# A change to a kernel

A Trainium2 kernel in raw Bass. Each change is traced through the code before it is run; then its result is given, and at the end why.

## The inputs

The reference program's inputs, by name, type and shape:

~~~text
x: float32 [4, 512, 256]
ctx_1024: float32 [4, 512, 256]
fside_BxSxS2_0: float32 [4, 512, 512]
mask_BxSxS2_ik1: int32 [4, 512, 512]
L0_attn_a_param: float32 [256]
L0_attn_w_in: float32 [8, 32, 32]
L0_attn_w_a: float32 [8, 32, 32]
L0_xattn_in_proj_w: float32 [768, 256]
L0_xattn_in_proj_b: float32 [768]
L0_xattn_out_w: float32 [256, 256]
L0_xattn_out_b: float32 [256]
L0_ffn_W_fc: float32 [1024, 256]
L0_ffn_b_fc: float32 [1024]
L0_ffn_A_fc: float32 [16, 256]
L0_ffn_B_fc: float32 [1024, 16]
L0_ffn_W_proj: float32 [256, 1024]
L0_ffn_b_proj: float32 [256]
L0_ffn_A_proj: float32 [16, 1024]
L0_ffn_B_proj: float32 [256, 16]
L1_attn_in_proj_weight: float32 [768, 256]
L1_attn_in_proj_bias: float32 [768]
L1_attn_out_proj_weight: float32 [256, 256]
L1_attn_out_proj_bias: float32 [256]
L1_xattn_wq_k: float32 [256, 256]
L1_xattn_wq_b: float32 [256]
L1_xattn_wk_k: float32 [256, 256]
L1_xattn_wk_b: float32 [256]
L1_xattn_wv_k: float32 [256, 256]
L1_xattn_wv_b: float32 [256]
L1_xattn_wo_k: float32 [256, 256]
L1_xattn_wo_b: float32 [256]
L1_ffn_g1: float32 [256]
L1_ffn_Wq: float32 [256, 256]
L1_ffn_Wdkv: float32 [256, 128]
L1_ffn_Wuk: float32 [128, 256]
L1_ffn_Wuv: float32 [128, 256]
L1_ffn_Wo: float32 [256, 256]
L1_ffn_g2: float32 [256]
L1_ffn_gate_w: float32 [256, 8]
L1_ffn_w1: float32 [8, 256, 512]
L1_ffn_w2: float32 [8, 512, 256]
~~~

## The kernel

This version passes the check below. Parts that the changes do not touch are left out, as marked.

~~~python
import concourse.bass as bass
from concourse import mybir
from contextlib import ExitStack
F32 = mybir.dt.float32
BF16 = mybir.dt.bfloat16
I32 = mybir.dt.int32
ALU = mybir.AluOpType
ACT = mybir.ActivationFunctionType
AX = mybir.AxisListType
P = 128
NB, S, D = 4, 512, 256
H, HD = 16, 16
NT = S // P
NC = D // P
G, J = 4, 4
F = 1024
NF = F // P
R = 16
LAT = 128
NE, EH = 8, 512
NH = EH // P
BANK = 512
QSCALE = 0.25
LN_EPS, RMS_EPS = 1e-5, 1e-6
LORA_SCALING = 2.0
QMAX = 127.0
ROUND = 1.5 * 2.0 ** 23
NEG = -998244352.0
LOWEST = -3.0e38
RMAX = bass.bass_isa.ReduceOp.max
Q_PARTS = (0, 0, 1, 1, 0, 2)
K_PARTS = (0, 1, 0, 1, 2, 0)
ROWS = len(Q_PARTS) * HD
Q_SLOPE = ROWS
K_SLOPE = ROWS + 3
ALL_ROWS = ROWS + 9
CLAMPED = {h: (0 if h < 7 else 1 if h < 9 else 2, 3 if h % 2 == 0 else 2) for h in range(11)}
CLAMP_AT = {}
# ... lines 39 to 42 left out
CLAMP_COLS = _at
PACK = [
# ... lines 45 to 54 left out
PACK_COLS = _at
QKVO = 3 * NC * D + G * D
CONST = {"ident": 0, "tri_q": P, "tri_k": 2 * P}
CONST_COLS = 3 * P
WINDOW, ALIBI, MASKED, CAUSAL = range(4)
STEPS = {WINDOW: 1, ALIBI: NT, MASKED: NT, CAUSAL: NT}
KINDS = (WINDOW, ALIBI, MASKED, CAUSAL)
QUADS_BEFORE = {WINDOW: 0, ALIBI: G, MASKED: G * 5, CAUSAL: G * 9}
QUADS = G * 13
def corrections(h, q):
    first, n = CLAMPED.get(h, (NT, 0))
    return [(d, CLAMP_AT[h] + m * (S - first * P) + (d - first) * P) for d in range(first, q + 1) for m in range(n)]
def steps_of(kind):
    n, out = STEPS[kind], []
    ahead = [("S", g, s, pair) for g in range(G) for s in range(n) for pair in range(2)]
    waiting = []
    def scores(count):
        for _ in range(min(count, len(ahead))):
            out.append(ahead.pop(0))
            _, g, s, pair = out[-1]
            tick()
            if (s, pair) == (n - 1, 1):
                out.append(("P", g, 0, 0))
                waiting.append([M_AFTER[kind], ("M", g, 0, 0)])
    def tick():
        for entry in waiting:
            entry[0] -= 1
        while waiting and waiting[0][0] <= 0:
            out.append(waiting.pop(0)[1])
    scores(2 * n + LEAD[kind])
    for g in range(G):
        for s in range(n):
            for pair in range(2):
                while waiting and waiting[0][1][1] <= g:
                    out.append(waiting.pop(0)[1])
                out.append(("T", g, s, pair))
                tick()
                scores(1)
            if s > 0:
                out.append(("V", g, s - 1, 0))
            elif g > 0:
                out.append(("V", g - 1, n - 1, 0))
                out.append(("N", g - 1, 0, 0))
    return out + [("V", G - 1, n - 1, 0), ("N", G - 1, 0, 0)]
LEAD = {WINDOW: 2, ALIBI: 4, MASKED: 4, CAUSAL: 4}
M_AFTER = {WINDOW: 1, ALIBI: 2, MASKED: 2, CAUSAL: 2}
EXPERT_WORK = [("up", 0, 0)]
for _e in range(NE):
    EXPERT_WORK += [("up", _e, m) for m in range(1, NH)]
    EXPERT_WORK += [("up", _e + 1, 0)] if _e + 1 < NE else []
    EXPERT_WORK += [("down", _e, m) for m in range(NT // 2)]
ITEMS = len(EXPERT_WORK)
ITEM_AT = {w: k for k, w in enumerate(EXPERT_WORK)}
EH_SLOTS = NH + 1
EXPERT_BANKS = (6, 7)
TAIL_BANKS = (6, 7, 0, 1)
def fill_plan():
    plan, at = {}, 0
    def put(place, n):
        nonlocal at
        n = min(n, ITEMS - at)
        plan[place] = (at, at + n)
        at += n
# ... lines 118 to 120 left out
    for a, kind in enumerate(KINDS):
# ... lines 122 to 124 left out
        for k, (what, g, s, pair) in enumerate(steps):
# ... lines 126 to 133 left out
FILL = {"load": 2, "gates": 2, "norm": 1, "xt": 0, "project": 3,
        "after": {WINDOW: (("V", 0, 0),), ALIBI: (("V", 1, 0), ("V", 3, 0)), MASKED: (("V", 0, 0), ("V", 2, 0)), CAUSAL: (("V", 1, 0),)}}
PLAN, FINAL = fill_plan()
assert FINAL[0] in ("attend", "project") and FINAL[1] == 3, FINAL
CATCH_UP = {"load", FINAL} | {(what, a) for what in ("xt", "project") for a in range(len(KINDS))}
class Events:
    def __init__(self, ctx, nc, name, per_turn, once=0):
        self.sem = ctx.enter_context(nc.semaphore(name))
        self.per_turn, self.once, self.name = per_turn, once, name
    def at(self, turn, count):
        return turn * self.per_turn + (self.once + count)
    def prior(self, turn, count):
        return turn * self.per_turn + (self.once + count - self.per_turn)
class Steps:
    def __init__(self, counted):
        self.counted, self.count, self.turn = counted, 0, None
    def one(self):
        self.count += 1
        return 1
    def so_far(self):
        return self.count if self.turn is None else self.counted.at(self.turn, self.count)
    def begin(self, turn):
        if self.turn is None:
            assert self.count == self.counted.once, (self.counted.name, "once", self.count)
        self.count, self.turn = 0, turn
    def end(self):
        assert self.count == self.counted.per_turn, (self.counted.name, "per turn", self.count)
VECTOR_ONCE, VECTOR_TURN = 25, 177
ACT_ONCE, ACT_TURN = 3, 1
def decoder(nc, ins, out):
    ctx = ExitStack()
    with ctx:
        def sb(name, shape, dt=F32):
            return ctx.enter_context(nc.sbuf_tensor(name, shape, dt))
        def events(name, per_turn, once=0):
            return Events(ctx, nc, name, per_turn, once)
        pack = sb("pack", [P, PACK_COLS])
        const = sb("const", [P, CONST_COLS], BF16)
        x = sb("x", [P, NT, D])
        y = sb("y", [P, NT, D])
        xt = sb("xt", [P, NC, S])
        ct = sb("ct", [P, NC, S])
        qs = sb("qs", [P, H, S], BF16)
        ks = sb("ks", [P, H, S], BF16)
        va = sb("va", [P, NT, H, 32])
        ones = sb("ones", [P, 32])
        ot = sb("ot", [P, G, S])
        big = sb("big", [P, 4 * J * S])
        side = sb("side", [P, max(CLAMP_COLS // 2, 2 * NT * S + NT * S // 2)])
        wa = sb("wa", [P, 2, QKVO])
        w1 = sb("w1", [P, 2, NC, EH])
        w2 = sb("w2", [P, 2, NH, D])
        ht = sb("ht", [P, NC, S])
        eh = sb("eh", [P, EH_SLOTS, S])
        ys = sb("ys", [P, NT, D])
        mx = sb("mx", [P, G, NT, J])
        mr = sb("mr", [P, NT, J])
        mp = sb("mp", [P, G, NT, 3, J], BF16)
        mrow = sb("mrow", [3 * J, S], BF16)
        stats = sb("stats", [P, NT, 6])
# ... lines 194 to 206 left out
        ps = ctx.enter_context(nc.psum_tensor("ps", [P, 8 * BANK], F32))
        def bank(b, n=1):
            return ps[:, b * BANK:(b + n) * BANK]
        def attention_weights(a):
            at, out = wa[:, a % 2, :], []
            for n, c in enumerate((NC, NC, NC, G)):
                out.append(at[:, n * NC * D:(n * NC + c) * D].rearrange("p (c n) -> p c n", c=c))
            return out
        def w(name):
            at, n = PACK_AT[name]
            return pack[:, at:at + n]
        def w3(name, a):
            return w(name).rearrange("p (a n) -> p a n", a=a)
        def part(at, *dims):
            n = 1
            for d in dims:
                n *= d
            v = big[:, at:at + n]
            if len(dims) == 2:
                return v.rearrange("p (a b) -> p a b", a=dims[0])
            return v.rearrange("p (a b c) -> p a b c", a=dims[0], b=dims[1])
# ... lines 228 to 234 left out
            "p (o i c s) -> p o i c s", o=2, i=3, c=NC)
        hid = part(0, NF, S)
        prob = part(0, 4, J, S)
        rank = big[:, 7168:7168 + 2 * NT * NE * NE].rearrange("p (a n) -> p a n", a=2)
        qtmp = big[:, 0:2048]
        lora = big[0:R, 2048:2048 + 2 * (D + F)]
        clamp = side[:, 0:CLAMP_COLS // 2].bitcast(BF16)
        grp = side[:, 0:NT * S].rearrange("p (a s) -> p a s", a=NT)
        neg = side[:, NT * S:2 * NT * S].rearrange("p (a s) -> p a s", a=NT)
        negt = side[:, 2 * NT * S:2 * NT * S + NT * S // 2].bitcast(BF16).rearrange(
            "p (a s) -> p a s", a=NT)
        rinv = xt[:, 0, :]
        recip = y[:, 2:4, :].rearrange("p a n -> p (a n)")
        identf = w("ident")
        identb = const[:, CONST["ident"]:CONST["ident"] + P]
        tri_q = const[:, CONST["tri_q"]:CONST["tri_q"] + P]
        tri_k = const[:, CONST["tri_k"]:CONST["tri_k"] + P]
        s_w = events("weights_loaded", 0, 16)
        s_c = events("constants_loaded", 0, 16 * 5)
        s_set = events("buffers_set", 0, 4)
        s_amax = events("weight_max", 0, 2)
        s_amaxall = events("weight_max_everywhere", 0, 2)
        s_lora = events("lora_product", 0, 4)
        s_loraused = events("lora_used", 0, 4)
        s_sp = events("softplus_exp", 0, 2)
        s_prep = events("weights_prepared", 0, 1)
        s_x = events("inputs_loaded", 16 * 2)
        s_alibi = events("alibi_loaded", 16 * 2)
        s_side = events("group_and_mask_loaded", 16 * 3)
        s_vec = events("vector_steps", VECTOR_TURN, VECTOR_ONCE)
        s_act = events("scalar_steps", ACT_TURN, ACT_ONCE)
        s_gates = events("gates_ready", 1)
# ... lines 267 to 270 left out
        s_z = events("output_tile_ready", 6 * NT)
# ... lines 272 to 289 left out
        s_op = events("operands_loaded", 16 * 12 * 4)
        s_va = events("values_ready", 4)
        s_s = events("scores_ready", J * QUADS)
        s_max = events("maximum_taken", J * QUADS)
        s_mp = events("maximum_split", 4 * G)
        s_mt = events("maximum_transposed", 4 * G)
        s_mc = events("maximum_copied", 4 * G)
        s_md = events("maximum_in_operand", 16 * 4 * G)
        s_t = events("key_major_ready", J * QUADS)
        s_exp = events("exp_done", J * QUADS)
        s_pg = events("grouped_ready", 2 * G * NT)
        s_pv = events("values_summed", QUADS)
        s_o = events("heads_normalised", 4 * G)
        s_h = events("hidden_ready", NF)
        s_hc = events("hidden_done", NF)
        s_item = events("expert_product", ITEMS)
        s_th = events("expert_tanh", NE * NH)
        s_done = events("expert_item_done", ITEMS)
        s_router = events("router_ready", 1)
        s_dif = events("router_shifted", 1)
        s_rexp = events("router_exp", 1)
        s_w1 = [events(f"expert_up_{i}_loaded", 16 * NE // 2) for i in range(2)]
        s_w2 = [events(f"expert_down_{i}_loaded", 16 * NE // 2) for i in range(2)]
        s_wa = [events(f"attention_weights_{i}_loaded", 16 * 2) for i in range(2)]
        s_ss = events("squares_summed", 2)
        s_out = events("stored", 16)
        def quad(kind, g, s):
            return QUADS_BEFORE[kind] + g * STEPS[kind] + s
        block = ctx.enter_context(nc.Block())
        @block.sync
        def _(sp):
# ... lines 321 to 326 left out
            def weights_up(turn, e):
                sp.dma_start(w1[:, e % 2, :, :], ins["w1"][e]).then_inc(s_w1[e % 2].sem, 16)
            def weights_down(turn, e):
                sp.dma_start(w2[:, e % 2, :, :], ins["w2"][e]).then_inc(s_w2[e % 2].sem, 16)
            def expert_items(turn, first, end):
                for k in range(first, end):
                    what, e, m = EXPERT_WORK[k]
                    if what == "up" and m == NH - 1 and e + 2 < NE:
                        sp.wait_ge(s_item.sem, s_item.prior(turn, k + 1))
                        weights_up(turn, e + 2)
                    if what == "down" and m == NT // 2 - 1 and e + 2 < NE:
                        sp.wait_ge(s_item.sem, s_item.prior(turn, k + 1))
                        weights_down(turn, e + 2)
            def store(turn, place):
                sp.wait_ge(s_final.sem, s_final.prior(turn, NT))
                sp.dma_start(place, ys[:, :, :]).then_inc(s_out.sem, 16)
            def sequence(turn, filled):
                def one(name):
                    return ins[name][bass.ds(turn, 1)].rearrange("a p n m -> (a p) n m")
                def fill(place):
                    if filled:
                        expert_items(turn, *PLAN[place])
                        if place == FINAL:
                            store(turn, o_out)
                def weights(a):
                    sp.dma_start(wa[:, a % 2, :], ins["attention"][a]).then_inc(s_wa[a % 2].sem, 16)
                x_in, c_in = one("x"), one("c")
                if filled:
                    o_out = out[bass.ds(turn - 1, 1)].rearrange("a p n m -> (a p) n m")
                sp.dma_start(xt[:, :, :], x_in).then_inc(s_x.sem, 16)
                sp.dma_start(ct[:, :, :], c_in).then_inc(s_x.sem, 16)
                weights(0)
# ... lines 359 to 364 left out
                for a, kind in enumerate(KINDS):
                    if kind in (ALIBI, MASKED):
                        sp.wait_ge(s_z.sem, s_z.at(turn, NT * 2 * a))
                        weights(a + 1)
                    if kind == ALIBI:
                        sp.wait_ge(s_pv.sem, s_pv.at(turn, QUADS_BEFORE[ALIBI]))
                        sp.dma_start(qs[Q_SLOPE:Q_SLOPE + 3, :, :], ins["q_rows"]).then_inc(s_alibi.sem, 16)
                    if kind == MASKED:
                        sp.wait_ge(s_pv.sem, s_pv.at(turn, QUADS_BEFORE[MASKED]))
                        sp.dma_start(neg.bitcast(I32), m_in).then_inc(s_side.sem, 16)
                        sp.dma_start(grp.bitcast(I32), mt_in).then_inc(s_side.sem, 16)
# ... lines 376 to 379 left out
                            sp.wait_ge(s_p[i].sem, s_p[i].at(turn, 2 * a + o + 1))
                            for slot in range(6):
                                if slots[slot] == i:
                                    sp.dma_start(dst[slot * HD:(slot + 1) * HD, :, :], parts[:, o, i, :, :])\
                                      .then_inc(s_op.sem, 16)
                    at = Q_SLOPE + 6 if kind == ALIBI else ROWS
                    fill(("xt", a))
                    fill(("project", a))
                    for k, (what, g, s, half_) in enumerate(steps_of(kind)):
                        if what == "M":
                            sp.wait_ge(s_mc.sem, s_mc.at(turn, G * a + g + 1))
                            sp.dma_start(qs[at:at + 3, J * g:J * g + J, :], mrow[:, :]).then_inc(s_md.sem, 16)
                        fill(("attend", a, k))
                    fill(("norm", a))
                    if a == 0:
                        fill("ffn_norm")
                    if a == 2:
                        fill("rms")
                sp.wait_ge(s_xt.sem, s_xt.at(turn, 6))
                for e in range(2):
                    weights_up(turn, e)
                    weights_down(turn, e)
            sequence(0, False)
            with sp.Fori(1, NB) as turn:
                sequence(turn, True)
# ... lines 405 to 408 left out
        def _(pe):
            def product(dst, lhs_rhs):
                for i, (lhs, rhs) in enumerate(lhs_rhs):
                    ins_ = pe.matmul(dst, lhs, rhs, start=(i == 0), stop=(i == len(lhs_rhs) - 1))
                return ins_
# ... lines 414 to 446 left out
            def sequence(turn, filled):
                def fill(place):
                    if filled:
                        expert_items(turn, *PLAN[place], EXPERT_BANKS)
# ... lines 451 to 459 left out
                for t in range(NT):
                    for c in range(NC):
                        i = pe.transpose(ps[:, 4 * BANK + t * D + c * P:4 * BANK + t * D + (c + 1) * P],
                                         xt[:, c, t * P:(t + 1) * P], identf)
                    i.then_inc(s_z.sem, 1)
                fill("rg")
                def to_feature_major(n, norm, src):
                    for t in range(NT):
                        pe.wait_ge(s_norm.sem, s_norm.at(turn, NT * norm + t + 1))
                        for c in range(NC):
                            i = pe.transpose(ps[:, (2 + c) * BANK + t * P:(2 + c) * BANK + (t + 1) * P],
                                             src[:, t, c * P:(c + 1) * P], identf)
                    i.then_inc(s_xtp.sem, 1)
                    pe.wait_ge(s_xt.sem, s_xt.at(turn, n + 1))
# ... lines 474 to 486 left out
                def attend(a, kind):
# ... lines 488 to 493 left out
                    for k, (what, g, s, pair) in enumerate(steps_of(kind)):
# ... lines 495 to 551 left out
                                        width = S - d * P
                                        col = CLAMP_AT[h] + p * width
                                        i = pe.matmul(dst[:, (d + s) * P:S], identb, clamp[:, col:col + S - (d + s) * P],
                                                      start=False, stop=(m == len(fixed) - 1))
                                i.then_inc(s_t.sem, 1)
                                key += 1
                        elif what == "V":
                            q_ = quad(kind, g, s)
                            pe.wait_ge(s_exp.sem, s_exp.at(turn, J * (q_ + 1)))
                            if kind == MASKED:
                                pe.wait_ge(s_pg.sem, s_pg.at(turn, 2 * (NT * g + s + 1)))
                            if s == 0 and (a or g):
                                pe.wait_ge(s_o.sem, s_o.at(turn, G * a + g))
                            slot = q_ % 2 if kind == MASKED else q_ % 3
                            first, last = s == 0, s == STEPS[kind] - 1
                            if kind == WINDOW:
                                for q in range(NT):
                                    t = slice(q * P, (q + 1) * P)
                                    for n in range(J):
                                        i = pe.matmul(bank(3)[32 * n:32 * n + 32, t], va[:, q, J * g + n, :],
                                                      prob[:, slot, n, t], start=True, stop=True, tile_position=(0, 32 * n))
                            elif kind == MASKED:
                                for n in range(J):
                                    pe.matmul(bank(3)[32 * n:32 * n + 32, :], ones[:, :], prob[:, slot, n, :],
                                              start=first, stop=False, tile_position=(0, 32 * n), skip_group_check=True)
                                for n in range(J):
                                    i = pe.matmul(bank(3)[32 * n:32 * n + 16, :], va[:, s, J * g + n, 0:HD],
                                                  prob[:, 2 + slot, n, :], start=False, stop=last,
                                                  tile_position=(0, 32 * n), skip_group_check=True)
                            else:
                                lo = s * P if kind == CAUSAL else 0
                                for n in range(J):
                                    i = pe.matmul(bank(3)[32 * n:32 * n + 32, lo:S], va[:, s, J * g + n, :],
                                                  prob[:, slot, n, lo:S], start=first, stop=last, tile_position=(0, 32 * n))
                            i.then_inc(s_pv.sem, 1)
                    fill(("attend", a, k))
                def project_out(a):
                    wo = attention_weights(a)[3]
                    pe.wait_ge(s_o.sem, s_o.at(turn, G * (a + 1)))
                    for t in range(NT):
                        i = product(ps[:, 4 * BANK + t * D:4 * BANK + (t + 1) * D],
                                    [(ot[:, g, t * P:(t + 1) * P], wo[:, g, :]) for g in range(G)])
                        i.then_inc(s_z.sem, 1)
                    fill(("norm", a))
                to_feature_major(0, 0, x)
                fill(("xt", 0))
                project(0, xt, ct)
                fill(("project", 0))
                attend(0, WINDOW)
                project_out(0)
                to_feature_major(1, 1, x)
                fc, proj = w3("fc", NC), w3("proj", NF)
                for m in range(NF):
                    if m >= 4:
                        pe.wait_ge(s_hc.sem, s_hc.at(turn, m - 3))
# ... lines 607 to 609 left out
                for t in range(NT):
                    i = product(ps[:, 4 * BANK + t * D:4 * BANK + (t + 1) * D],
                                [(hid[:, m, t * P:(t + 1) * P], proj[:, m, :]) for m in range(NF)])
                    i.then_inc(s_z.sem, 1)
                fill("ffn_norm")
                to_feature_major(2, 2, x)
# ... lines 616 to 628 left out
                to_feature_major(4, 5, y)
                product(bank(0), [(w3("m_lat", NC)[:, n, :], xt[:, n, :]) for n in range(NC)]).then_inc(s_lat.sem, 1)
                pe.wait_ge(s_latc.sem, s_latc.at(turn, 1))
                lat = ct[:, 0:1, :]
# ... lines 633 to 647 left out
        def _(act):
# ... lines 649 to 651 left out
            act.wait_ge(s_act.sem, step.so_far())
            act.activation(small[:, 4:6], small[:, 2:4], ACT.Copy, bias=1.0).then_inc(s_act.sem, step.one())
            act.wait_ge(s_act.sem, step.so_far())
            act.activation(small[:, 6:8], small[:, 4:6], ACT.Ln).then_inc(s_act.sem, step.one())
            act.wait_ge(s_prep.sem, 1)
            def expert_items(turn, first, end, ring):
                for k in range(first, end):
                    what, e, m = EXPERT_WORK[k]
                    if what == "up":
                        act.wait_ge(s_item.sem, s_item.prior(turn, k + 1))
                        act.activation(eh[:, (NH * e + m) % EH_SLOTS, :], bank(ring[k % len(ring)]), ACT.Tanh, scale=0.5)\
                           .then_inc(s_th.sem, 1)
            def sequence(turn, filled):
                step.begin(turn)
                def fill(place):
                    if filled:
                        expert_items(turn, *PLAN[place], EXPERT_BANKS)
# ... lines 669 to 681 left out
                fill("rg")
                def copy_xt(n, dst=xt):
                    act.wait_ge(s_xtp.sem, s_xtp.at(turn, n + 1))
                    act.activation(dst[:, :, :].rearrange("p c s -> p (c s)"), bank(2, 2), ACT.Copy).then_inc(s_xt.sem, 1)
                def squares():
                    for t in range(NT):
                        i = act.activation(big[:, 6144 + t * D:6144 + (t + 1) * D], x[:, t, :], ACT.Square, accum_out=ve[:, t:t + 1])
                    return i
                def split(a, qb, kb):
                    for o, (b, scale) in enumerate(((qb, QSCALE), (kb, 1.0))):
                        act.wait_ge(s_proj.sem, s_proj.at(turn, 3 * a + o + 1))
                        for c in range(NC):
                            bias = b[:, c:c + 1] if b is not None else 0.0
                            i = act.activation(parts[:, o, 0, c, :], bank(2 * o + c), ACT.Identity, bias=bias, scale=scale)
                        i.then_inc(s_p[0].sem, 1)
                        for c in range(NC):
                            bias = b[:, c:c + 1] if b is not None else 0.0
                            i = act.activation(qk[:, o, c, :], bank(2 * o + c), ACT.Identity, bias=bias, scale=scale)
                        i.then_inc(s_f.sem, 1)
                def attend(a, kind):
                    key = J * QUADS_BEFORE[kind]
                    for k, (what, g, s, pair) in enumerate(steps_of(kind)):
                        if k:
                            fill(("attend", a, k - 1))
                        if what == "M":
                            act.wait_ge(s_mt.sem, s_mt.at(turn, G * a + g + 1))
                            if a or g:
                                act.wait_ge(s_md.sem, s_md.at(turn, 16 * (G * a + g)))
                            act.activation(mrow[:, :], bank(2)[0:3 * J, :].bitcast(BF16)[:, 0:S], ACT.Copy)\
                               .then_inc(s_mc.sem, 1)
                        elif what == "T":
                            q_ = quad(kind, g, s)
                            ring = 2 if kind == MASKED else 3
                            slot = q_ % ring
                            if pair == 0 and q_ - ring >= QUADS_BEFORE[kind]:
                                act.wait_ge(s_pv.sem, s_pv.at(turn, q_ - ring + 1))
                            lo = s * P if kind == CAUSAL else 0
                            for n in (2 * pair, 2 * pair + 1):
                                act.wait_ge(s_t.sem, s_t.at(turn, key + 1))
                                act.activation(prob[:, slot, n, lo:S], bank(4 + key % 2)[:, lo:S], ACT.Exp)\
                                   .then_inc(s_exp.sem, 1)
                                key += 1
                    fill(("attend", a, k))
# ... lines 725 to 751 left out
                act.wait_ge(s_lat.sem, s_lat.at(turn, 1))
                act.activation(ct[:, 0, :], bank(0), ACT.Copy).then_inc(s_latc.sem, 1)
                fill(("xt", 3))
                split(3, None, None)
# ... lines 756 to 759 left out
                squares().then_inc(s_ss.sem, 1)
                copy_xt(5, ht)
                act.wait_ge(s_dif.sem, s_dif.at(turn, 1))
                act.activation(logit[:, 2, :], logit[:, 1, :], ACT.Exp).then_inc(s_rexp.sem, 1)
                step.end()
            sequence(0, False)
            with act.Fori(1, NB) as turn:
                sequence(turn, True)
            expert_items(NB, 0, ITEMS, TAIL_BANKS)
        @block.gpsimd
        def _(pool):
            pool.memset(va[:, :, :, :].rearrange("p t h n -> p (t h n)"), 1.0).then_inc(s_set.sem, 1)
            pool.memset(ones[:, 0:HD], 0.0).then_inc(s_set.sem, 1)
            pool.memset(ones[:, HD:32], 1.0).then_inc(s_set.sem, 1)
            pool.memset(small[:, 14:15], 0.25).then_inc(s_set.sem, 1)
            for n in range(2):
                pool.wait_ge(s_amax.sem, n + 1)
                pool.partition_all_reduce(small[:, 20 + n:21 + n], small[:, 18 + n:19 + n], P, RMAX)\
                    .then_inc(s_amaxall.sem, 1)
            pool.wait_ge(s_c.sem, 16 * 5)
            def final_inverse_root(turn):
                pool.wait_ge(s_fvar.sem, s_fvar.prior(turn, 1))
                pool.tensor_tensor(frstd[:, :], fve[:, :], half[:, :], ALU.pow).then_inc(s_frstd.sem, 1)
            def sequence(turn, filled):
                def inverse_root(n):
                    pool.wait_ge(s_var.sem, s_var.at(turn, n + 1))
                    pool.tensor_tensor(rstd[:, :], ve[:, :], half[:, :], ALU.pow).then_inc(s_rstd.sem, 1)
                def add_bias(n, name):
                    pool.wait_ge(s_xtp.sem, s_xtp.at(turn, n + 1))
                    pool.tensor_tensor(x[:, :, :], x[:, :, :], w(name).rearrange("p (a n) -> p a n", a=1)
                                       .to_broadcast([P, NT, D]), ALU.add).then_inc(s_bias.sem, 1)
                for n, name in enumerate(("l0_ob", "proj_b", "l1_ob", "x_ob")):
                    inverse_root(n)
                    add_bias(n, name)
                inverse_root(4)
                inverse_root(5)
                if filled:
                    final_inverse_root(turn)
                inverse_root(6)
            sequence(0, False)
            with pool.Fori(1, NB) as turn:
                sequence(turn, True)
            final_inverse_root(NB)
        @block.vector
        def _(dve):
            step = Steps(s_vec)
            dve.wait_ge(s_w.sem, 16)
            dve.wait_ge(s_set.sem, 4)
            ap = w("a_param")
            dve.tensor_scalar(small[:, 0:2], ap, -1.0, None, ALU.mult).then_inc(s_vec.sem, step.one())
            dve.wait_ge(s_vec.sem, step.so_far())
            dve.tensor_tensor(small[:, 0:2], small[:, 0:2], ap, ALU.max).then_inc(s_sp.sem, 1)
            for name, at in (("l0_qb", 8), ("l1_qb", 10), ("x_qb", 16)):
                dve.tensor_scalar(small[:, at:at + 2], w(name), QSCALE, None, ALU.mult).then_inc(s_vec.sem, step.one())
            for n, name in enumerate(("fc", "proj")):
                dve.tensor_reduce(small[:, 18 + n:19 + n], w(name), AX.X, ALU.max, apply_absolute_value=True)\
                   .then_inc(s_amax.sem, 1)
            scale, inv = small[:, 20:22], small[:, 22:24]
            dve.wait_ge(s_amaxall.sem, 2)
            dve.tensor_scalar(scale, scale, 1.0 / QMAX, None, ALU.mult).then_inc(s_vec.sem, step.one())
            dve.wait_ge(s_vec.sem, step.so_far())
            dve.reciprocal(inv, scale).then_inc(s_vec.sem, step.one())
            dve.wait_ge(s_vec.sem, step.so_far())
            for n, name in enumerate(("fc", "proj")):
                wt = w(name)
                dve.tensor_scalar(qtmp, wt, inv[:, n:n + 1], ROUND, ALU.mult, ALU.add).then_inc(s_vec.sem, step.one())
                dve.wait_ge(s_vec.sem, step.so_far())
                dve.tensor_scalar(qtmp, qtmp, -ROUND, QMAX, ALU.add, ALU.min).then_inc(s_vec.sem, step.one())
                dve.wait_ge(s_vec.sem, step.so_far())
                dve.tensor_scalar(qtmp, qtmp, -QMAX - 1.0, scale[:, n:n + 1], ALU.max, ALU.mult).then_inc(s_vec.sem, step.one())
                dve.wait_ge(s_vec.sem, step.so_far())
                dve.tensor_tensor(qtmp, qtmp, wt, ALU.subtract).then_inc(s_vec.sem, step.one())
# ... lines 832 to 834 left out
                dve.wait_ge(s_lora.sem, n + 1)
                dve.scalar_tensor_tensor(wt, bank(4 * n, 4), LORA_SCALING, wt, ALU.mult, ALU.add).then_inc(s_vec.sem, step.one())
            dve.wait_ge(s_act.sem, ACT_ONCE)
            e_, u_, l_ = small[:, 2:4], small[:, 4:6], small[:, 6:8]
            dve.tensor_scalar(u_, u_, -1.0, 1e-30, ALU.add, ALU.add).then_inc(s_vec.sem, step.one())
            dve.tensor_scalar(l_, l_, 1e-30, None, ALU.add).then_inc(s_vec.sem, step.one())
            dve.wait_ge(s_vec.sem, step.so_far())
            dve.reciprocal(u_, u_).then_inc(s_vec.sem, step.one())
            dve.wait_ge(s_vec.sem, step.so_far())
            dve.tensor_tensor(l_, l_, u_, ALU.mult).then_inc(s_vec.sem, step.one())
            dve.wait_ge(s_vec.sem, step.so_far())
            dve.tensor_tensor(l_, l_, e_, ALU.mult).then_inc(s_vec.sem, step.one())
            dve.tensor_scalar(small[:, 12:14], ap, 0.0, None, ALU.max).then_inc(s_vec.sem, step.one())
            dve.wait_ge(s_vec.sem, step.so_far())
            dve.tensor_tensor(l_, l_, small[:, 12:14], ALU.add).then_inc(s_vec.sem, step.one())
            dve.wait_ge(s_vec.sem, step.so_far())
            dve.tensor_scalar(small[:, 12:14], l_, -4.0, None, ALU.mult).then_inc(s_prep.sem, 1)
            carried = []
            def carry():
                dve.memset(spare[:, len(carried):len(carried) + 1], 0.0)
                carried.append(0)
            def expert_item(turn, k, ring):
                what, e, m = EXPERT_WORK[k]
                src = bank(ring[k % len(ring)])
                if what == "up":
                    slot = eh[:, (NH * e + m) % EH_SLOTS, :]
                    dve.wait_ge(s_th.sem, s_th.prior(turn, NH * e + m + 1))
                    dve.scalar_tensor_tensor(slot, slot, 1.0, src, ALU.add, ALU.mult).then_inc(s_done.sem, 1)
                else:
                    dve.wait_ge(s_item.sem, s_item.prior(turn, k + 1))
# ... lines 865 to 870 left out
            def final_norm(turn):
# ... lines 872 to 881 left out
                for t in range(NT):
                    dve.tensor_scalar(ys[:, t, :], ys[:, t, :], fmv[:, t, 0:1], frstd[:, t:t + 1],
                                      ALU.subtract, ALU.mult).then_inc(s_final.sem, 1)
            def sequence(turn, filled):
                step.begin(turn)
                carried.clear()
                todo = list(range(ITEMS))
                def fill(place):
                    if not filled:
                        return
                    first, end = PLAN[place]
                    while todo and todo[0] < (end if place in CATCH_UP else first):
                        expert_item(turn, todo.pop(0), EXPERT_BANKS)
                    if place == FINAL:
                        final_norm(turn)
                fill("load")
                def z(t):
                    return ps[:, 4 * BANK + t * D:4 * BANK + (t + 1) * D]
                dve.wait_ge(s_decay.sem, s_decay.at(turn, 1))
                dve.tensor_tensor(stp, dec, dec, ALU.mult).then_inc(s_vec.sem, step.one())
                dve.wait_ge(s_vec.sem, step.so_far())
                dve.tensor_scalar(stp, stp, 1.0, None, ALU.min).then_inc(s_sq.sem, 1)
                dve.scalar_tensor_tensor(gx, tg[:, 0, :, :], 1.0, xt[:, :, :], ALU.add, ALU.mult).then_inc(s_vec.sem, step.one())
                dve.wait_ge(s_vec.sem, step.so_far())
                dve.wait_ge(s_mult.sem, s_mult.at(turn, 1))
# ... lines 907 to 910 left out
                dve.wait_ge(s_vec.sem, step.so_far())
                dve.tensor_tensor(xt[:, :, :], xt[:, :, :], st, ALU.add).then_inc(s_rg.sem, 1)
                fill("gates")
                def moments(n, src):
# ... lines 915 to 923 left out
                    for t in range(NT):
                        dve.tensor_scalar(x[:, t, :], src(t), mv[:, t, 0:1], rstd[:, t:t + 1],
                                          ALU.subtract, ALU.mult).then_inc(s_norm.sem, 1)
                def layer_norm(n, zi):
                    for t in range(NT):
                        if t % 2 == 0:
                            dve.wait_ge(s_z.sem, s_z.at(turn, NT * zi + t + 2))
                        if zi and t == 0:
                            dve.wait_ge(s_bias.sem, s_bias.at(turn, zi))
                        if zi:
                            dve.tensor_tensor(y[:, t, :], z(t), x[:, t, :], ALU.add).then_inc(s_vec.sem, step.one())
                    if zi:
                        dve.wait_ge(s_vec.sem, step.so_far())
                    moments(n, (lambda t: y[:, t, :]) if zi else z)
                def rms_norm(n, k, gain):
                    dve.wait_ge(s_ss.sem, s_ss.at(turn, k + 1))
                    dve.tensor_scalar(ve[:, :], ve[:, :], 1.0 / D, RMS_EPS, ALU.mult, ALU.add).then_inc(s_var.sem, 1)
                    dve.wait_ge(s_rstd.sem, s_rstd.at(turn, n + 1))
                    for t in range(NT):
                        dve.scalar_tensor_tensor(y[:, t, :], x[:, t, :], rstd[:, t:t + 1], w(gain), ALU.mult, ALU.mult)\
                           .then_inc(s_norm.sem, 1)
# ... lines 945 to 964 left out
                def attend(a, kind):
                    score = J * QUADS_BEFORE[kind]
                    for k, (what, g, s, pair) in enumerate(steps_of(kind)):
# ... lines 968 to 985 left out
                        elif what == "P":
                            m, p3 = mx[:, g, :, :], mp[:, g, :, :, :]
                            dve.wait_ge(s_max.sem, s_max.at(turn, J * (QUADS_BEFORE[kind] + (g + 1) * STEPS[kind])))
                            dve.tensor_scalar(p3[:, :, 0, :], m, -1.0, None, ALU.mult).then_inc(s_vec.sem, step.one())
                            dve.wait_ge(s_vec.sem, step.so_far())
                            dve.scalar_tensor_tensor(mr[:, :, :], m, -1.0, p3[:, :, 0, :], ALU.mult, ALU.subtract).then_inc(s_vec.sem, step.one())
                            dve.wait_ge(s_vec.sem, step.so_far())
                            dve.tensor_copy(p3[:, :, 1, :], mr[:, :, :]).then_inc(s_vec.sem, step.one())
                            dve.wait_ge(s_vec.sem, step.so_far())
                            dve.tensor_tensor(p3[:, :, 2, :], mr[:, :, :], p3[:, :, 1, :], ALU.subtract).then_inc(s_mp.sem, 1)
                        elif what == "T":
                            if kind == MASKED:
                                q_ = quad(kind, g, s)
                                slot = q_ % 2
                                dve.wait_ge(s_exp.sem, s_exp.at(turn, J * q_ + 2 * pair + 2))
                                if pair == 0 and q_ - 2 >= QUADS_BEFORE[kind]:
                                    dve.wait_ge(s_pv.sem, s_pv.at(turn, q_ - 1))
                                if NT * g + s + pair == 0:
                                    dve.wait_ge(s_side.sem, s_side.at(turn, 16 * 3))
                                for n in (2 * pair, 2 * pair + 1):
                                    i = dve.tensor_tensor(prob[:, 2 + slot, n, :], prob[:, slot, n, :], grp[:, s, :], ALU.mult)
                                i.then_inc(s_pg.sem, 1)
                        elif what == "N":
                            dve.wait_ge(s_pv.sem, s_pv.at(turn, quad(kind, g, STEPS[kind] - 1) + 1))
                            dve.reciprocal(recip, bank(3)).then_inc(s_vec.sem, step.one())
                            dve.wait_ge(s_vec.sem, step.so_far())
                            carry()
                            dve.stream_shuffle(rinv, recip, [HD] * 32).then_inc(s_vec.sem, step.one())
                            dve.wait_ge(s_vec.sem, step.so_far())
                            dve.tensor_tensor(ot[:, g, :], bank(3), rinv, ALU.mult).then_inc(s_o.sem, 1)
                    fill(("attend", a, k))
                layer_norm(0, 0)
                fill("rg")
                fill(("xt", 0))
                split(0, "l0_vb")
                fill(("project", 0))
                attend(0, WINDOW)
                layer_norm(1, 1)
                fill(("norm", 0))
                layer_norm(2, 2)
                fill("ffn_norm")
                fill(("xt", 1))
# ... lines 1028 to 1032 left out
                dve.wait_ge(s_side.sem, s_side.at(turn, 16 * 2))
                dve.tensor_scalar(neg, neg.bitcast(I32), -NEG, NEG, ALU.mult, ALU.add).then_inc(s_vec.sem, step.one())
                dve.tensor_scalar(negt, grp.bitcast(I32), -NEG, NEG, ALU.mult, ALU.add).then_inc(s_negt.sem, 1)
                dve.wait_ge(s_vec.sem, step.so_far())
                fill(("xt", 2))
# ... lines 1038 to 1050 left out
                for t in range(NT):
                    if t % 2 == 0:
                        dve.wait_ge(s_z.sem, s_z.at(turn, NT * 5 + t + 2))
                    dve.scalar_tensor_tensor(ys[:, t, :], x[:, t, :], 2.0, z(t), ALU.mult, ALU.add).then_inc(s_vec.sem, step.one())
                dve.wait_ge(s_vec.sem, step.so_far())
                for t in range(NT):
# ... lines 1057 to 1079 left out
                for t in range(NT):
                    r1 = rank[:, 1, t * NE * NE:(t + 1) * NE * NE]
                    dve.tensor_tensor(r1, r1, w("before"), ALU.mult).then_inc(s_vec.sem, step.one())
                dve.wait_ge(s_vec.sem, step.so_far())
                dve.tensor_tensor(rank[:, 0, :], rank[:, 0, :], rank[:, 1, :], ALU.add).then_inc(s_vec.sem, step.one())
# ... lines 1085 to 1087 left out
                dve.wait_ge(s_rexp.sem, s_rexp.at(turn, 1))
                dve.scalar_tensor_tensor(lr, lr, 2.0, le, ALU.is_lt, ALU.mult).then_inc(s_vec.sem, step.one())
                dve.wait_ge(s_vec.sem, step.so_far())
                dve.tensor_reduce(gat[:, 1, :], lr.rearrange(te, t=NT), AX.X, ALU.add).then_inc(s_vec.sem, step.one())
                dve.wait_ge(s_vec.sem, step.so_far())
                dve.reciprocal(gat[:, 2, :], gat[:, 1, :]).then_inc(s_vec.sem, step.one())
                dve.wait_ge(s_vec.sem, step.so_far())
                for t in range(NT):
                    dve.tensor_scalar(comb[:, t, :], lr[:, t * NE:(t + 1) * NE], gat[:, 2, t:t + 1], 0.5, ALU.mult, ALU.mult).then_inc(s_vec.sem, step.one())
                dve.wait_ge(s_vec.sem, step.so_far())
                assert not filled or not todo
# ... lines 1099 to 1106 left out
def by_heads(np, v):
    a = v.reshape(v.shape[:-1] + (H // NC, NC, HD))
    return np.ascontiguousarray(np.moveaxis(a, (-3, -2, -1), (-1, -3, -2))).reshape(v.shape)
def lay_out(np, i):
    def rows(m):
        return np.ascontiguousarray(m.reshape(m.shape[0] // P, P, -1).transpose(1, 0, 2)).reshape(P, -1)
    def padded(m):
        out = np.zeros((G, J, 32, D), np.float32)
        out[:, :, 0:HD] = m.reshape(G, J, HD, D)
        return np.ascontiguousarray(out.reshape(G, P, D).transpose(1, 0, 2)).reshape(P, G * D)
    def column(v):
        return np.ascontiguousarray(v.reshape(-1, P).T)
    def everywhere(v):
        return np.broadcast_to(v.reshape(1, -1), (P, v.size))
    def diagonal(m):
        out = np.zeros((NC, P, P), np.float32)
        for h in range(8):
            c, at = h // 4, 32 * (h % 4)
            out[c, at:at + 32, at:at + 32] = m[h]
        return np.ascontiguousarray(out.transpose(1, 0, 2)).reshape(P, NC * P)
# ... lines 1127 to 1138 left out
    for name, wq, wk, wv, wo, bq, bk, bv, bo in (
        ("l0", w0[:D].T, w0[D:2 * D].T, w0[2 * D:].T, i["L0_xattn_out_w"].T,
         b0[:D], b0[D:2 * D], b0[2 * D:], i["L0_xattn_out_b"]),
        ("l1", w1[:D].T, w1[D:2 * D].T, w1[2 * D:].T, i["L1_attn_out_proj_weight"].T,
         b1[:D], b1[D:2 * D], b1[2 * D:], i["L1_attn_out_proj_bias"]),
        ("x", i["L1_xattn_wq_k"], i["L1_xattn_wk_k"], i["L1_xattn_wv_k"], i["L1_xattn_wo_k"],
# ... lines 1145 to 1154 left out
    def tiles(a):
        return np.ascontiguousarray(a.reshape(NB, a.shape[1] // P, P, a.shape[2]).transpose(0, 2, 1, 3))
# ... lines 1157 to 1167 left out
    def in_parts(v):
        out = []
        for _ in range(3):
            out.append(v.astype(bf16))
            v = (v - out[-1].astype(np.float32)).astype(np.float32)
        return out
# ... lines 1174 to 1176 left out
    one = np.ones((3, H, S), bf16)
# ... lines 1178 to 1188 left out
def kernel(**inputs):
# ... lines 1190 to 1194 left out
    ins = {name: nc.dram_tensor(f"in_{name}", a.shape, mybir.dt.from_np(a.dtype), kind="ExternalInput").ap()
           for name, a in arrays.items()}
    out = nc.dram_tensor("out", (NB, P, NT, D), F32, kind="ExternalOutput").ap()
# ... lines 1198 to 1202 left out
~~~

## The check

Each version is built for the chip and then run in the instruction-level simulator with its race detector on. The run must end, and the outputs must be finite and agree with the reference within bounds. A version can fail by a data race, a semaphore race, a deadlock, NaN or inf, wrong values, a read of memory that it has not written, or a refusal by the build. The simulator fills memory that was never written with NaN and refuses most reads of bytes that still belong to an earlier tile.

## Change 1, to the kernel above

~~~diff
--- before.py
+++ after.py
@@ -79,24 +79,37 @@
     def tick():
         for entry in waiting:
             entry[0] -= 1
-        while waiting and waiting[0][0] <= 0:
-            out.append(waiting.pop(0)[1])
+        take(lambda count, entry: count <= 0)
+    def take(due):
+        for late in [w for w in waiting if due(*w)]:
+            waiting.remove(late)
+            out.append(late[1])
+    def way_out(g):
+        out.append(("C", g, 0, 0))
+        waiting.append([R_AFTER[kind], ("R", g, 0, 0)])
+        waiting.append([N_AFTER[kind], ("N", g, 0, 0)])
     scores(2 * n + LEAD[kind])
     for g in range(G):
         for s in range(n):
             for pair in range(2):
-                while waiting and waiting[0][1][1] <= g:
-                    out.append(waiting.pop(0)[1])
+                take(lambda count, entry: entry[:2] == ("M", g))
                 out.append(("T", g, s, pair))
                 tick()
                 scores(1)
             if s > 0:
                 out.append(("V", g, s - 1, 0))
             elif g > 0:
+                take(lambda count, entry: entry[1] < g - 1)
                 out.append(("V", g - 1, n - 1, 0))
-                out.append(("N", g - 1, 0, 0))
-    return out + [("V", G - 1, n - 1, 0), ("N", G - 1, 0, 0)]
+                way_out(g - 1)
+    take(lambda count, entry: True)
+    out.append(("V", G - 1, n - 1, 0))
+    way_out(G - 1)
+    take(lambda count, entry: True)
+    return out
 LEAD = {WINDOW: 2, ALIBI: 4, MASKED: 4, CAUSAL: 4}
+R_AFTER = {WINDOW: 2, ALIBI: 4, MASKED: 3, CAUSAL: 4}
+N_AFTER = {WINDOW: 4, ALIBI: 8, MASKED: 6, CAUSAL: 8}
 M_AFTER = {WINDOW: 1, ALIBI: 2, MASKED: 2, CAUSAL: 2}
 EXPERT_WORK = [("up", 0, 0)]
 for _e in range(NE):
@@ -158,7 +171,7 @@
         self.count, self.turn = 0, turn
     def end(self):
         assert self.count == self.counted.per_turn, (self.counted.name, "per turn", self.count)
-VECTOR_ONCE, VECTOR_TURN = 25, 177
+VECTOR_ONCE, VECTOR_TURN = 25, 161
 ACT_ONCE, ACT_TURN = 3, 1
 def decoder(nc, ins, out):
     ctx = ExitStack()
@@ -176,6 +189,7 @@
         qs = sb("qs", [P, H, S], BF16)
         ks = sb("ks", [P, H, S], BF16)
         va = sb("va", [P, NT, H, 32])
+        sums = sb("sums", [P, J * S // P])
         ones = sb("ones", [P, 32])
         ot = sb("ot", [P, G, S])
         big = sb("big", [P, 4 * J * S])
@@ -244,7 +258,8 @@
         negt = side[:, 2 * NT * S:2 * NT * S + NT * S // 2].bitcast(BF16).rearrange(
             "p (a s) -> p a s", a=NT)
         rinv = xt[:, 0, :]
-        recip = y[:, 2:4, :].rearrange("p a n -> p (a n)")
+        sum_rows = ot[HD:P:32, :, :]
+        recip_rows = xt[HD:P:32, 1, :]
         identf = w("ident")
         identb = const[:, CONST["ident"]:CONST["ident"] + P]
         tri_q = const[:, CONST["tri_q"]:CONST["tri_q"] + P]
@@ -299,6 +314,10 @@
         s_exp = events("exp_done", J * QUADS)
         s_pg = events("grouped_ready", 2 * G * NT)
         s_pv = events("values_summed", QUADS)
+        s_oc = events("heads_copied", 4 * G)
+        s_sum_in = events("sums_spread", 16 * 4 * G)
+        s_rc = events("reciprocals_ready", 4 * G)
+        s_rc_in = events("reciprocals_in_rows", 16 * 4 * G)
         s_o = events("heads_normalised", 4 * G)
         s_h = events("hidden_ready", NF)
         s_hc = events("hidden_done", NF)
@@ -389,6 +408,12 @@
                         if what == "M":
                             sp.wait_ge(s_mc.sem, s_mc.at(turn, G * a + g + 1))
                             sp.dma_start(qs[at:at + 3, J * g:J * g + J, :], mrow[:, :]).then_inc(s_md.sem, 16)
+                        if what == "C":
+                            sp.wait_ge(s_oc.sem, s_oc.at(turn, G * a + g + 1))
+                            sp.dma_start(sums[:, :], sum_rows[:, g, :]).then_inc(s_sum_in.sem, 16)
+                        if what == "R":
+                            sp.wait_ge(s_rc.sem, s_rc.at(turn, G * a + g + 1))
+                            sp.dma_start(recip_rows, sums[:, :]).then_inc(s_rc_in.sem, 16)
                         fill(("attend", a, k))
                     fill(("norm", a))
                     if a == 0:
@@ -561,7 +586,7 @@
                             if kind == MASKED:
                                 pe.wait_ge(s_pg.sem, s_pg.at(turn, 2 * (NT * g + s + 1)))
                             if s == 0 and (a or g):
-                                pe.wait_ge(s_o.sem, s_o.at(turn, G * a + g))
+                                pe.wait_ge(s_oc.sem, s_oc.at(turn, G * a + g))
                             slot = q_ % 2 if kind == MASKED else q_ % 3
                             first, last = s == 0, s == STEPS[kind] - 1
                             if kind == WINDOW:
@@ -587,11 +612,14 @@
                     fill(("attend", a, k))
                 def project_out(a):
                     wo = attention_weights(a)[3]
-                    pe.wait_ge(s_o.sem, s_o.at(turn, G * (a + 1)))
-                    for t in range(NT):
-                        i = product(ps[:, 4 * BANK + t * D:4 * BANK + (t + 1) * D],
-                                    [(ot[:, g, t * P:(t + 1) * P], wo[:, g, :]) for g in range(G)])
-                        i.then_inc(s_z.sem, 1)
+                    for groups in (range(G - 1), (G - 1,)):
+                        pe.wait_ge(s_o.sem, s_o.at(turn, G * a + groups[-1] + 1))
+                        for t in range(NT):
+                            for g in groups:
+                                i = pe.matmul(ps[:, 4 * BANK + t * D:4 * BANK + (t + 1) * D], ot[:, g, t * P:(t + 1) * P],
+                                              wo[:, g, :], start=(g == 0 and t % 2 == 0), stop=(g == G - 1), skip_group_check=True)
+                            if g == G - 1:
+                                i.then_inc(s_z.sem, 1)
                     fill(("norm", a))
                 to_feature_major(0, 0, x)
                 fill(("xt", 0))
@@ -709,6 +737,9 @@
                                 act.wait_ge(s_md.sem, s_md.at(turn, 16 * (G * a + g)))
                             act.activation(mrow[:, :], bank(2)[0:3 * J, :].bitcast(BF16)[:, 0:S], ACT.Copy)\
                                .then_inc(s_mc.sem, 1)
+                        elif what == "C":
+                            act.wait_ge(s_pv.sem, s_pv.at(turn, quad(kind, g, STEPS[kind] - 1) + 1))
+                            act.activation(ot[:, g, :], bank(3), ACT.Copy).then_inc(s_oc.sem, 1)
                         elif what == "T":
                             q_ = quad(kind, g, s)
                             ring = 2 if kind == MASKED else 3
@@ -1005,14 +1036,15 @@
                                 for n in (2 * pair, 2 * pair + 1):
                                     i = dve.tensor_tensor(prob[:, 2 + slot, n, :], prob[:, slot, n, :], grp[:, s, :], ALU.mult)
                                 i.then_inc(s_pg.sem, 1)
+                        elif what == "R":
+                            dve.wait_ge(s_sum_in.sem, s_sum_in.at(turn, 16 * (G * a + g + 1)))
+                            dve.reciprocal(sums[:, :], sums[:, :]).then_inc(s_rc.sem, 1)
                         elif what == "N":
-                            dve.wait_ge(s_pv.sem, s_pv.at(turn, quad(kind, g, STEPS[kind] - 1) + 1))
-                            dve.reciprocal(recip, bank(3)).then_inc(s_vec.sem, step.one())
+                            dve.wait_ge(s_rc_in.sem, s_rc_in.at(turn, 16 * (G * a + g + 1)))
+                            carry()
+                            dve.stream_shuffle(rinv, xt[:, 1, :], [HD] * 32).then_inc(s_vec.sem, step.one())
                             dve.wait_ge(s_vec.sem, step.so_far())
-                            carry()
-                            dve.stream_shuffle(rinv, recip, [HD] * 32).then_inc(s_vec.sem, step.one())
-                            dve.wait_ge(s_vec.sem, step.so_far())
-                            dve.tensor_tensor(ot[:, g, :], bank(3), rinv, ALU.mult).then_inc(s_o.sem, 1)
+                            dve.tensor_tensor(ot[:, g, :], ot[:, g, :], rinv, ALU.mult).then_inc(s_o.sem, 1)
                     fill(("attend", a, k))
                 layer_norm(0, 0)
                 fill("rg")
~~~

### Trace

1. Hunks in order.
- `steps_of`: `take`, `way_out`, new kinds "C" and "R"; "N" becomes delayed (`R_AFTER`, `N_AFTER`).
- `VECTOR_TURN` 177 to 161.
- New SBUF `sums` [128, 16].
- `recip` goes; `sum_rows` = `ot[16:128:32]`, `recip_rows` = `xt[16:128:32, 1, :]`.
- Four new event sets: `s_oc`, `s_sum_in`, `s_rc`, `s_rc_in`.
- SP: two DMAs, ot rows to `sums`, and `sums` to xt rows.
- PE: V waits `s_oc` for `s_o`; `project_out` is split into groups 0-2 and 3, banks 4-5.
- ACT: "C" copies bank 3 to `ot`.
- DVE: "R" is a reciprocal in place; "N" shuffles `xt[:, 1, :]` and multiplies `ot` in place.

2. The count. Old N made two `s_vec` steps (reciprocal, shuffle) for 16 groups, 32 in all. New N makes one, the shuffle; the reciprocal now increments `s_rc`. 177 - 16 = 161 agrees. `carry()` is still called once per N.

3. The WINDOW list, by hand (n = 1, LEAD 2, so `scores(4)` comes first): S(0,0) S(0,1) P0 S(1,0), then M0 falls due at that tick, S(1,1) P1.
- g=0: T, S(2,0), T, S(2,1), P2, with M1 in between.
- g=1: T, M2, S(3,0), T, S(3,1), P3; then V0, C0, with R(0) waiting at 2 and N(0) at 4.
- g=2: T(2,0) ticks, M3 comes out; T(2,1) ticks, R(0) comes out. `take(lambda count, entry: entry[1] < g - 1)` brings out N(0). Then V1, C1.
- g=3: T, T, R(1), N(1), V2, C2. The tail is R2, N2, V3, C3, R3, N3.

Correction on the place of M0: P0 adds M0 to the waiting list after its own tick, and the tick of S(1,0) brings it out; that is what was written. R precedes N for each group, and each N(g) precedes C(g+1).

4. Can bank 3 be overwritten before it is copied? PE V for s == 0 waits `s_oc.at(turn, G * a + g)`, so C(g-1) has finished. ACT C waits `s_pv` of the last V. Each C follows its V in every engine's list, so there is no wait cycle: ACT C0 needs V0, and V1 needs C0. Between attentions, `project_out` waits `s_o` of group 3, which follows `s_oc`, before `to_feature_major` uses bank 3. Closed.

5. Can ACT overwrite `ot` that PE still reads in the preceding `project_out`? C of the next attention waits `s_pv` of a matmul issued later on PE; the Trainium skill's TensorE page states that matmuls start and finish in program order. Closed.

6. `project_out`. Groups 0-2 write banks 4 and 5 once `s_o` reaches G*a+3. Could ACT still be reading banks 4-5 in its exponentials? PE itself has passed V(3, last), whose `s_exp.at(turn, J * (q_ + 1))` covers all of them. Start is set only for g == 0 and even t. t=0 clears the whole 2 KiB bank's bits; t=1, g=0 then overwrites its own 256 columns, as the Trainium skill's PSUM page describes for one first matmul per bank. Later groups add. t=2 does the same in bank 5. `s_z` rises four times, at group 3. Sound.

7. `ot` between the spread and N. The DMA reads `ot[16::32, g]`; N(g) writes it after `s_rc_in`, which follows `s_rc`, which follows `s_sum_in`. Ordered. ot and `sums` both hold 4*512 = 128*16 = 2048 elements in the same flat order, so the values return to the right columns. A DMA between unlike shapes also stands in `qs[at:at + 3, J * g:J * g + J, :], mrow[:, :]`.

8. `xt[:, 1, :]`. The shuffle takes partition 16 of each quadrant, exactly the row written by the DMA; the other partitions hold earlier xt data, written by the input load or `copy_xt`. Does PE still read xt for the projection? V, issued after `project`, precedes C and R through `s_pv`. Does the DMA for R(g+1) strike shuffle(g)? It needs `s_rc`(g+1), raised by a DVE instruction after N(g), and DVE has waited for its shuffle on `s_vec`. Ordered.

9. `sums` has one copy for all groups. Its accesses: DMA C(g) writes; reciprocal R(g) reads and writes; DMA R(g) reads; DMA C(g+1) writes again. What orders the last pair? SP's lines for "C" are `sp.wait_ge(s_oc.sem, ...)` and the `dma_start` into `sums`. SP never waits on `s_rc_in`; only DVE N does.

10. Does `s_oc` carry it indirectly? Take turn 0, WINDOW, R(0) and C(1). SP: wait `s_rc` >= 1, issue `recip_rows <- sums`; N is nothing on SP; then wait `s_oc` >= 2, issue `sums <- sum_rows[:, 1, :]`. `s_oc` = 2 comes from ACT C1, after `s_pv` = 2 from V1. V1 waits `s_exp` for group 1 and `s_oc` >= 1. Group 1's scores, maximum and exponentials all precede R(0) in the list. DVE N(0), the only waiter on `s_rc_in` 16, gives `s_o`, which PE no longer waits for here. No S follows N(0) in WINDOW, so the score and maximum ring cannot tie PE to it. `fill` does nothing in turn 0 (`filled` is False). Part of PE's `attend` is left out, but V's waits are printed, and the hidden S, M and T steps needed for V1 come earlier in the list.

11. So `s_oc` may already be 2 when SP issues the read of `sums`, and the overwrite follows with no wait. Does the shared queue order them? The Trainium skill's DMA page says that nothing orders DMAs across engines and that sharing a queue is no substitute for a wait on the completion semaphore. It does say that when a later descriptor on one engine's queue completes, the earlier one has finished reading. Both transfers have a slowest dimension of 4 against 128, so k = 4 on the same low engines, with like shares; the bytes would often come out right. Still, that describes a per-engine pipeline, not a semaphore edge between the two DMAs. The pair remains unordered in the program.

12. Other occurrences: R(1)/C(2) and R(2)/C(3) in WINDOW, and R(2)/C(3) in ALIBI and CAUSAL, where N(2) comes out just before V(3, 3) and all S steps are spent. Across attentions, C(a+1, 0) follows `project_out`'s `s_o`, hence `s_rc_in`; ordered there.

13. Weighing. Deadlock, counts, PSUM and operand forms show no fault. The one fault is the write of `sums` for group g+1 against the DMA still reading it for group g, met first in turn 0, WINDOW. The forecast is a data race; the remaining doubt is whether the detector takes DMAs of one queue as ordered.

Verdict before the run: it fails with a data race (chance of passing: 27 in 100).

### Result

The version passed the check.

## Why change 1 passed

A near version was refused by the build:

~~~text
AssertionError: ran out of SBUF while allocating tensor stats (dt.float32[128, 4, 6]); need 96B, have 64B (base=229280, top=229344)
  line 1232, in kernel: decoder(nc, ins, out)
  line 208, in decoder: stats = sb("stats", [P, NT, 6])
  line 180, in sb: return ctx.enter_context(nc.sbuf_tensor(name, shape, dt))
~~~

From that version to this one (the hunks that bear on the fault; 3 others are left out):

~~~diff
--- before.py
+++ after.py
@@ -190,5 +190,4 @@
         ks = sb("ks", [P, H, S], BF16)
         va = sb("va", [P, NT, H, 32])
-        recip = sb("recip", [P, S])
         sums = sb("sums", [P, J * S // P])
         ones = sb("ones", [P, 32])
@@ -260,6 +259,6 @@
             "p (a s) -> p a s", a=NT)
         rinv = xt[:, 0, :]
-        sum_rows = ot[:, :, :].rearrange("(n r) g s -> n r g s", r=32)[:, HD, :, :]
-        recip_rows = recip[:, :].rearrange("(n r) s -> n r s", r=32)[:, HD, :]
+        sum_rows = ot[HD:P:32, :, :]
+        recip_rows = xt[HD:P:32, 1, :]
         identf = w("ident")
         identb = const[:, CONST["ident"]:CONST["ident"] + P]
@@ -619,5 +618,5 @@
                             for g in groups:
                                 i = pe.matmul(ps[:, 4 * BANK + t * D:4 * BANK + (t + 1) * D], ot[:, g, t * P:(t + 1) * P],
-                                              wo[:, g, :], start=(g == 0), stop=(g == G - 1), skip_group_check=True)
+                                              wo[:, g, :], start=(g == 0 and t % 2 == 0), stop=(g == G - 1), skip_group_check=True)
                             if g == G - 1:
                                 i.then_inc(s_z.sem, 1)
@@ -1045,5 +1043,5 @@
                             dve.wait_ge(s_rc_in.sem, s_rc_in.at(turn, 16 * (G * a + g + 1)))
                             carry()
-                            dve.stream_shuffle(rinv, recip[:, :], [HD] * 32).then_inc(s_vec.sem, step.one())
+                            dve.stream_shuffle(rinv, xt[:, 1, :], [HD] * 32).then_inc(s_vec.sem, step.one())
                             dve.wait_ge(s_vec.sem, step.so_far())
                             dve.tensor_tensor(ot[:, g, :], ot[:, g, :], rinv, ALU.mult).then_inc(s_o.sem, 1)
~~~

The near version stopped in the build. Its message: `stats` needs 96B, have 64B. The differing line that takes SBUF space is `recip = sb("recip", [P, S])`: 512 fp32, 2048 bytes per partition. This version puts the reciprocals in `recip_rows = xt[HD:P:32, 1, :]`, and the shuffle reads `xt[:, 1, :]`; only `sums`, 64 bytes, is new. The message decides here.

The borrowed rows hold, from the printed lines: V on PE follows the projection, DVE N waits `s_rc_in`, and the shuffle is waited on before the next reciprocal.

The place easiest to break in the arithmetic is `start=(g == 0 and t % 2 == 0)`. Tiles 0 and 1 share bank 4 and stay open until group 3. By the PSUM page, a first matmul clears the whole bank's bits on the quadrants that it writes. With the near version's `start=(g == 0)`, tile 1 would clear tile 0's bits and tile 0's group 3 would overwrite its partial sum: not run.

The reuse of `sums` has no semaphore edge. Likely the checker accepts the order of the two DMAs on SP's queue. The DMA page says an earlier descriptor on one engine's queue has finished reading when a later one completes.

The trace in hindsight. Steps 11 and 13 went wrong. The missing semaphore edge between `sp.dma_start(recip_rows, sums[:, :])` and `sp.dma_start(sums[:, :], sum_rows[:, g, :])` is real, but the earlier DMA only reads `sums` and the later one writes it. Step 11 quoted the read-completion rule, then relied on the general warning, which concerns a later read of earlier written data. Step 13 forecast that the detector rejects this pair, though it named that point as its remaining doubt. Both DMAs sit on SP and, by the page's rule for k, use the lowest 4 engines. Matching shares per engine are not stated there, so the chip is not settled.

Step 12's list is short: the recount adds R(1)/C(2) in ALIBI and CAUSAL, where N(1) comes after T(2, 3, 1), and R(2)/C(3) in MASKED, where N(2) comes after T(3, 3, 1). No step weighed SBUF space, which the near version exhausted; for 64 added bytes no total could be formed from the print. Step 6 was right.

To carry over. When one DMA's source is overwritten by a later DMA, check whether both use the same queue and engines, and separate write-after-read from read-after-write. When accumulation groups sharing a PSUM bank and quadrant are split and interleaved, check that only the first matmul in that bank and quadrant has `start`.
